# Two-layer decoder with Mamba blocks, cross-attention and ternary feed-forward

A Trainium2 kernel in raw Bass, and a series of changes to it. Each change is traced through the code, then its result is given.

After a setup that loads and ternarises weights, five engines each run their own instruction stream over B = 4 sequences. In every round of the loop an engine interleaves, step by step, phase a of sequence b (the first Mamba block with its scan) and phase r of sequence b - 1 (cross-attention, feed-forward, the second Mamba block, then attention and feed-forward again). Most activations stay in SBUF buffers such as `xcur`, `res` and `work`; matmuls go to the PSUM tensors `G`, `Y` and `R`. A `Signal` turns a sequence number and a position into a semaphore threshold, and `Links` counts marked instructions of one engine so that the same engine can wait for them. At the end of a round each engine drains and adds one to `round_done`, and no engine starts the next round before all five have done so.

## The inputs

The reference program's inputs, by name, type and shape:

~~~text
x: float32 [4, 512, 256]
ctx_1024: float32 [4, 64, 256]
mask_SxS2_bk0: bool [512, 64]
L0_attn_norm_w: float32 [256]
L0_attn_in_proj_w: float32 [1024, 256]
L0_attn_conv_w: float32 [512, 4]
L0_attn_conv_b: float32 [512]
L0_attn_x_proj_w: float32 [48, 512]
L0_attn_dt_proj_w: float32 [512, 16]
L0_attn_dt_proj_b: float32 [512]
L0_attn_A_log: float32 [512, 16]
L0_attn_Dp: float32 [512]
L0_attn_out_proj_w: float32 [256, 512]
L0_xattn_Wq: float32 [256, 256]
L0_xattn_Wk: float32 [256, 256]
L0_xattn_Wv: float32 [256, 256]
L0_xattn_Wo: float32 [256, 256]
L0_ffn_w_gate: float32 [1024, 256]
L0_ffn_w_up: float32 [1024, 256]
L0_ffn_w_down: float32 [256, 1024]
L1_attn_in_proj_w: float32 [768, 256]
L1_attn_conv_w: float32 [512, 1, 4]
L1_attn_conv_b: float32 [512]
L1_attn_x_proj_w: float32 [128, 512]
L1_attn_dt_proj_w: float32 [512, 512]
L1_attn_dt_proj_b: float32 [512]
L1_attn_A_log: float32 [512, 64]
L1_attn_D: float32 [512]
L1_attn_out_proj_w: float32 [256, 512]
L1_xattn_fm_w: float32 [16, 16]
L1_xattn_fm_b: float32 [16]
L1_xattn_fc_w: float32 [256, 512]
L1_xattn_fc_b: float32 [256]
L1_ffn_ln1_g: float32 [256]
L1_ffn_ln1_b: float32 [256]
L1_ffn_w1: float32 [1024, 256]
L1_ffn_b1: float32 [1024]
L1_ffn_ln2_g: float32 [1024]
L1_ffn_ln2_b: float32 [1024]
L1_ffn_w2: float32 [256, 1024]
L1_ffn_b2: float32 [256]
~~~

## The kernel

This version passes the check below. Parts that the changes do not touch are left out, as marked.

~~~python
import numpy as np
import concourse.bass as bass
from concourse import mybir
from contextlib import ExitStack
P = 128
B, S, D = 4, 512, 256
T = S // P
KD = D // P
E = 512
J = E // P
N = 16
R_DT = 16
DBL = R_DT + 2 * N
TAPS = 4
PAD = TAPS - 1
CTX = 64
HD = 16
HPB = P // HD
PAIRS = HPB // 2
VW = 2 * HD + 1
FF = 1024
KF = FF // P
HALF = FF // 2
NG = 8
SCAN_STEPS = (N // NG) * J * (NG // 2)
MAGIC = 12582912.0
LN2 = 0.6931471805599453
LP_LEAD = -0.008539197696065145
LP_ROOT = 2.485816
LP_PAIRS = ((0.94338271, 1.19595692 ** 2), (-0.41215137, 1.89275996 ** 2), (-1.86992382, 1.38354564 ** 2))
LP_GAIN = -LP_LEAD
class Signal:
    def __init__(self, sem, per):
        self.sem, self.per = sem, per
    def at(self, b, k=None):
        return b * self.per + (self.per if k is None else k)
class Links:
    def __init__(self, eng, signal, b):
        self.eng, self.signal, self.b, self.n = eng, signal, b, 0
    def mark(self, ins):
        ins.then_inc(self.signal.sem, 1)
        self.n += 1
        return self.n
    def wait(self, mark):
        self.eng.wait_ge(self.signal.sem, self.signal.at(self.b, mark))
    def link(self, ins):
        self.wait(self.mark(ins))
    def done(self, what):
        assert self.n == self.signal.per, (what, self.n, self.signal.per)
def decoder(nc, w, out, scratch):
    fp32, bf16, u8 = mybir.dt.float32, mybir.dt.bfloat16, mybir.dt.uint8
    ALU, ACT, AX = mybir.AluOpType, mybir.ActivationFunctionType, mybir.AxisListType
    es = ExitStack()
    with es:
        def sb(name, shape, dt=fp32):
            return es.enter_context(nc.sbuf_tensor(name, shape, dt))
        def signal(name, per=1):
            return Signal(es.enter_context(nc.semaphore(name)), per)
        ident = sb("ident", [P, P])
        ident_h = sb("ident_h", [P, P], bf16)
        head_of = sb("head_of", [P, HPB])
        pair_rows = sb("pair_rows", [HPB, PAIRS, P])
        eye_h = sb("eye_h", [CTX, HPB * CTX], bf16)
        ones = sb("ones", [P, P])
        neg_half = sb("neg_half", [P, T])
# ... lines 66 to 85 left out
        TERN = ("gate", "up", "down", "w1", "w2")
# ... lines 87 to 110 left out
        WORK = 8448
# ... lines 112 to 114 left out
        def part(at, n, dt=fp32, rows=P):
            v = work[0:rows, at:at + n]
            return v if dt is fp32 else v.bitcast(dt)
# ... lines 118 to 129 left out
        def oT(k):
            return oT_b[:, k, :] if k < KD else xrT[:, k - KD, :]
# ... lines 132 to 145 left out
        statt, mvt, rst = sb("statt", [P, 2, 6]), sb("mvt", [P, T, 2]), sb("rst", [P, 2, T])
        stage = [work[:, 0:2048], work[:, 2048:4096], work[:, 4096:6144],
                 u[:, :, :].rearrange("p j s -> p (j s)"), delta[:, :, :].rearrange("p j s -> p (j s)")]
        eye_stage = zs[0:CTX, 0, :]
        maskT_8 = zs[0:CTX, 1, :].bitcast(u8)[:, 0:S]
        mask_8 = zs[:, 2, :].bitcast(u8)[:, 0:T * CTX].rearrange("p (t c) -> p t c", t=T)
        def blocks_of(name):
            return w[name].rearrange("(k p) n -> p k n", p=P)
        LOAD_LIST = [(ident[:], w["ident"]), (head_of[:], w["head_of"]), (pair_rows[:], w["pair_rows"]), (eye_stage, w["eye"]),
                     (maskT_8, w["maskT"]), (mask_8, w["mask"].rearrange("(t p) c -> p t c", p=P)),
                     (w_x0[:], blocks_of("x0T")), (w_dt0[:], w["dt0T"]), (w_out0[:], blocks_of("out0T")),
                     (wq[:], blocks_of("WqT")), (wk[:], blocks_of("WkT")), (wv[:], blocks_of("WvT")), (wo[:], blocks_of("WoT")),
                     (w_in1[:], blocks_of("in1T")), (w_dt1[:], blocks_of("dt1T")), (w_out1[:], blocks_of("out1T")),
                     (w_fc[:], blocks_of("fcT")), (cols[:, 0:23], w["cols"][:, 0:23]), (cols[:, 24:56], w["cols"][:, 23:55]),
                     (bias_rows[0:1, :], w["bias_rows"][0:1, :]), (bias_rows[32:33, :], w["bias_rows"][1:2, :]),
                     (a_neg[:], blocks_of("A_log"))]
        LOAD_LIST += [(dst[:], w[n].partition_broadcast(P)) for dst, n in
                      ((ln1_g, "ln1_g"), (ln1_b, "ln1_b"), (b2, "b2"), (b1, "b1"), (ln2_g, "ln2_g"), (ln2_b, "ln2_b"))]
        LOADS = len(LOAD_LIST)
        G = es.enter_context(nc.psum_tensor("G", [P, 4, S], fp32))
        Y = es.enter_context(nc.psum_tensor("Y", [P, S], fp32))
        R = [es.enter_context(nc.psum_tensor(f"R{i}", [P, S], fp32)) for i in range(3)]
        ld_weights, ld_raw, ld_fm = (Signal(es.enter_context(nc.semaphore(n)), 16) for n in ("ld_weights", "ld_raw", "ld_fm"))
        fm_zero, set_link, w_sums, w_total, a_exp, set_done = (
            signal(n) for n in ("fm_zero", "set_link", "w_sums", "w_total", "a_exp", "set_done"))
        passed = signal("passed")
        round_done = signal("round_done", 5)
        a_v, a_a, a_g = signal("a_vector_link", 22), signal("a_scalar_link", 2), signal("a_gpsimd_link", 2)
        r_v, r_g = signal("r_vector_link", 142), signal("r_gpsimd_link", 15)
        ld_x, ld_win, ld_res, st_bc = signal("ld_x", 16), signal("ld_win", 16), signal("ld_res", 16), signal("st_bc", 16)
        ld_bc = [signal(f"ld_bc{i}", 16 * (N // NG)) for i in range(NG)]
        sq_ready, rms_ready, xs_ready, pads_zero = (signal(n) for n in ("sq_ready", "rms_ready", "xs_ready", "pads_zero"))
        xT_ps, xT_ready = signal("xT_ps", KD), signal("xT_ready", KD)
        in_ps, xi_ready, zth_ready, zs_ready = signal("in_ps", 2 * J), signal("xi_ready", J), signal("zth_ready", J), signal("zs_ready", J)
        conv_ready, xth_ready, xc_ready = signal("conv_ready", J), signal("xth_ready", J), signal("xc_ready", J)
        dbl_ps, dbl_ready, dt_ps, v_ready = signal("dbl_ps"), signal("dbl_ready"), signal("dt_ps", J), signal("v_ready", J)
        w_ready, lp_square, lp_used = signal("w_ready", 2), signal("lp_square", 6), signal("lp_used", 6)
        delta_ready, u_ready, skip_ready = signal("delta_ready", 2), signal("u_ready", 2), signal("skip_ready")
# ... lines 184 to 189 left out
        q_ps, q_ready, kv_ps, kf_ready = signal("q_ps", 2 * KD), signal("q_ready", 2 * KD), signal("kv_ps", 2), signal("kf_ready", 2)
        vbd_zero, vbd_ready, kbd_ready = signal("vbd_zero", 2), signal("vbd_ready", 2), signal("kbd_ready", 2 * KD)
        lg_ps, mx_ready, mt_ps, nmt_ready = signal("lg_ps", 16), signal("mx_ready", 16), signal("mt_ps", 4), signal("nmt_ready", 4)
        st_ps, pt_ready, av_ps, o_ready = (signal(n, 16) for n in ("st_ps", "pt_ready", "av_ps", "o_ready"))
        ot_ps, oT_ready, proj_ps, at_sum = signal("ot_ps", 6), signal("oT_ready", 6), signal("proj_ps", 8), signal("at_sum", 8)
        mv_ready, rs_ready, ln_ready = signal("mv_ready", 6), signal("rs_ready", 6), signal("ln_ready", 6)
        xq_ready, xqt_ps, xqT_ready = signal("xq_ready", 2), signal("xqt_ps", 2), signal("xqT_ready", 2)
        up_ps, gth_ready, up_used = signal("up_ps", 16), signal("gth_ready", 8), signal("up_used", 16)
        hq_ready, hqt_ps, hqT_ready, down_ps, ff_sum = (signal(n, 8) for n in ("hq_ready", "hqt_ps", "hqT_ready", "down_ps", "ff_sum"))
        gelu_ready, mvt_ready, rst_ready, hn_ready, hl_ready = (signal(n, T) for n in ("gelu_ready", "mvt_ready", "rst_ready", "hn_ready", "hl_ready"))
        xln_ready, xb_ready, pads1_zero = signal("xln_ready"), signal("xb_ready"), signal("pads1_zero")
        u_ps, ui_ready, uc_ready, v1_ps, th1_ready, y1_ready, out1_ps, m_sum = (
            signal(n, J) for n in ("u_ps", "ui_ready", "uc_ready", "v1_ps", "th1_ready", "y1_ready", "out1_ps", "m_sum"))
        V, A, G_, PE, SP = nc.vector, nc.scalar, nc.gpsimd, nc.tensor, nc.sync
        Gm = G
        def ts(t, n=P):
            return slice(t * n, (t + 1) * n)
        def tensor_setup(pe):
            pe.wait_ge(w_sums.sem, 1)
            PE.matmul(R[0][:, 0:5], ones[:], w_sum, start=True, stop=True).then_inc(w_total.sem, 1)
            pe.wait_ge(set_done.sem, 1)
        def tensor_a(pe, b):
            pe.wait_ge(xs_ready.sem, xs_ready.at(b))
            for k in range(KD):
                for t in range(T):
                    last = PE.transpose(Gm[:, k, ts(t)], xs[:, t, ts(k)], ident[:])
# ... lines 216 to 249 left out
        def tensor_states(pe, b, s):
            group, at = s // 4, s % 4
            pe.wait_ge(prod_ready.sem, prod_ready.at(b, s + 1))
            if at == 0 and group > 0:
                pe.wait_ge(y_taken.sem, y_taken.at(b, group))
            for i in range(2):
                last = PE.matmul(Y[:], ident[:], prod[:, s % 2, i, :], start=at == 0 and i == 0, stop=at == 3 and i == 1)
            last.then_inc(prod_used.sem, 1)
        def tensor_transpose(pe, b, use, src, ready):
            pe.wait_ge(ready.sem, ready.at(b, use[0]))
            for k in range(KD):
                for t in range(T):
                    last = PE.transpose(R[k][:, ts(t)], src[:, t, ts(k)], ident[:])
                last.then_inc(tr_ps.sem, 1)
        def tensor_attention(pe, b, n, src, ready, use):
            blocks, first_block, tr = (KD, 0, 0) if n == 0 else (2 * KD, KD, 2 * KD)
            F = n + 1
# ... lines 267 to 319 left out
                def scores(i):
                    if i >= 2:
                        pe.wait_ge(pt_ready.sem, pt_ready.at(b, g0 + i - 1))
                    bank = R[i % 2 * 2][:]
                    for f in range(F):
                        PE.matmul(bank, kbd[:, f, ts(i)], qf[:, f, m, :], start=f == 0, stop=False)
                    last = PE.matmul(bank, pair_rows[:, i, :], nmt, start=False, stop=n == 1)
                    if n == 0:
                        last = PE.matmul(bank, eye_h[:, 0:P], mbias[:], start=False, stop=True)
                    last.then_inc(st_ps.sem, 1)
# ... lines 330 to 431 left out
        def tensor_r(pe, b):
            yield from tensor_attention(pe, b, 0, x1, x1_ready, (1,))
            yield from tensor_ff(pe, b, 0)
            yield from tensor_mamba(pe, b)
            yield from tensor_attention(pe, b, 1, xcur, ln_ready, (3,))
            yield
            yield
            yield from tensor_ff(pe, b, 1)
        def scalar_setup(act):
            act.wait_ge(ld_weights.sem, LOADS * 16)
            A.activation(a_neg[:, :, :], a_neg[:, :, :], ACT.Exp).then_inc(a_exp.sem, 1)
            act.wait_ge(set_done.sem, 1)
        def scalar_a(act, b):
            act.wait_ge(ld_x.sem, ld_x.at(b))
# ... lines 446 to 507 left out
        def scalar_transpose(act, b, use):
            for k in range(KD):
                act.wait_ge(tr_ps.sem, tr_ps.at(b, KD * use + k + 1))
                A.activation(xrT[:, k, :], R[k][:], ACT.Copy).then_inc(tr_ready.sem, 1)
        def scalar_attention(act, b, n):
# ... lines 513 to 531 left out
            last.then_inc(kf_ready.sem, 1)
            act.wait_ge(vbd_zero.sem, vbd_zero.at(b, n + 1))
            vps = R[1][:, P:P + D].rearrange("p (g h e) -> p g h e", h=2, e=HD)
            for h in range(2):
# ... lines 536 to 604 left out
        def scalar_r(act, b):
            yield from scalar_attention(act, b, 0)
            yield from scalar_ff(act, b, 0)
            yield from scalar_mamba(act, b)
            yield from scalar_attention(act, b, 1)
            yield
            yield
            yield from scalar_ff(act, b, 1)
        def gpsimd_setup(pool):
            G_.memset(fm[:, :], 0.0).then_inc(fm_zero.sem, 1)
            pool.wait_ge(set_done.sem, 1)
        def inverse_root(pool, b, links, out_, var, tmp, n, ready):
            links.link(G_.tensor_tensor(tmp, var, eps[:, 0:n], ALU.add))
            G_.tensor_tensor(out_, tmp, neg_half[:, 0:n], ALU.pow).then_inc(ready.sem, 1)
# ... lines 619 to 652 left out
        def gate_y(pool, b, j):
            pool.wait_ge(y_taken.sem, y_taken.at(b, J + j + 1))
            G_.tensor_tensor(yacc[:, j, :], yacc[:, j, :], zs[:, j, :], ALU.mult).then_inc(y_gated.sem, 1)
        def gpsimd_norm(pool, b, links, use):
            pool.wait_ge(mv_ready.sem, mv_ready.at(b, use + 1))
            inverse_root(pool, b, links, rs_r[:, 1, :], mv_r[:, :, 1], rs_r[:, 0, :], T, rs_ready)
        def gpsimd_r(pool, b):
# ... lines 660 to 681 left out
            yield
            pool.wait_ge(ln_ready.sem, ln_ready.at(b, 5))
            links.link(G_.tensor_tensor(xln[:, :, :], xln[:, :, :], ln1_g[:, :].unsqueeze(1).to_broadcast([P, T, D]), ALU.mult))
            G_.tensor_tensor(xln[:, :, :], xln[:, :, :], ln1_b[:, :].unsqueeze(1).to_broadcast([P, T, D]), ALU.add).then_inc(xln_ready.sem, 1)
            G_.tensor_tensor(res[:, :, :], xcur[:, :, :], b2[:, :].unsqueeze(1).to_broadcast([P, T, D]), ALU.add).then_inc(xb_ready.sem, 1)
            yield
            yield
# ... lines 689 to 702 left out
        def vector_setup(dve):
            n = [0]
            def link(ins):
                n[0] += 1
                ins.then_inc(set_link.sem, 1)
                dve.wait_ge(set_link.sem, n[0])
            V.memset(ones[:], 1.0)
            V.memset(neg_half[:], -0.5)
            V.memset(eps[:], 1e-5)
            V.memset(decay[:], 0.9)
            for q, (a, _) in enumerate(LP_PAIRS):
                V.memset(lp_bias[:, q:q + 1], a * (LP_GAIN ** 0.5 if q == 0 else 1.0))
            dve.wait_ge(ld_weights.sem, LOADS * 16)
# ... lines 716 to 727 left out
            dve.wait_ge(ld_raw.sem, 5 * 16)
            for i, raw in enumerate(stage):
                last = V.tensor_reduce(w_sum[:, i:i + 1], raw, AX.X, ALU.add, apply_absolute_value=True)
            last.then_inc(w_sums.sem, 1)
            dve.wait_ge(w_total.sem, 1)
            link(V.tensor_scalar(w_mean, R[0][:, 0:5], 1.0 / (D * FF), 1e-5, ALU.mult, ALU.max))
            link(V.reciprocal(w_inv, w_mean))
            for i, raw in enumerate(stage):
                link(V.tensor_scalar(raw, raw, w_inv[:, i:i + 1], 1.0, ALU.mult, ALU.min))
                link(V.tensor_scalar(raw, raw, -1.0, MAGIC, ALU.max, ALU.add))
                last = V.tensor_scalar(tern[i][:], raw, MAGIC, None, ALU.subtract)
            link(last)
            V.memset(mx, 0.0).then_inc(set_done.sem, 1)
        def vector_norm_stats(dve, links, src, marks, stat, mv, ready):
            made = []
            for t in range(T):
                links.wait(marks[t])
                made.append(links.mark(V.bn_stats(stat[:, t, :], src[:, t, :])))
            links.wait(made[-1])
            dve.sem_inc(passed.sem, 1)
            for t in range(T):
                last = V.bn_aggr(mv[:, t, :], stat[:, t, :])
            last.then_inc(ready.sem, 1)
        def vector_norm_apply(dve, dst, src, mv, rs, ready):
            for t in range(T):
                last = V.tensor_scalar(dst[:, t, :], src[:, t, :], mv[:, t, 0:1], rs[:, 1, t:t + 1], ALU.subtract, ALU.mult)
            last.then_inc(ready.sem, 1)
        def vector_a(dve, b, with_r):
            links = Links(dve, a_v, b)
            V.memset(xi[:, :, 0:PAD], 0.0).then_inc(pads_zero.sem, 1)
            dve.wait_ge(pads_zero.sem, pads_zero.at(b))
            yield
            marks = [None] * J
            for tap in range(TAPS):
                for j in range(J):
                    weight, src = conv_w0[:, j * TAPS + tap:j * TAPS + tap + 1], xi[:, j, tap:tap + S]
                    if tap == 0:
                        dve.wait_ge(xi_ready.sem, xi_ready.at(b, j + 1))
                        ins = V.tensor_scalar(xc[:, j, :], src, weight, conv_b0[:, j:j + 1], ALU.mult, ALU.add)
                    else:
                        links.wait(marks[j])
                        ins = V.scalar_tensor_tensor(xc[:, j, :], src, weight, xc[:, j, :], ALU.mult, ALU.add)
                    if tap < TAPS - 1:
                        marks[j] = links.mark(ins)
                    else:
                        ins.then_inc(conv_ready.sem, 1)
            yield
            for j in range(J):
# ... lines 776 to 782 left out
            for h in range(2):
                half = slice(2 * h, 2 * h + 2)
                dve.wait_ge(w_ready.sem, w_ready.at(b, h + 1))
                links.link(V.scalar_tensor_tensor(delta[:, half, :], yacc[:, half, :], -LP_ROOT, yacc[:, half, :], ALU.add, ALU.mult))
                for q, (_, c) in enumerate(LP_PAIRS):
                    n = 3 * h + q
                    dve.wait_ge(lp_square.sem, lp_square.at(b, n + 1))
# ... lines 790 to 815 left out
            for t in range(T):
                dve.wait_ge(out0_ps.sem, out0_ps.at(b, t + 1))
                marks.append(links.mark(V.scalar_tensor_tensor(x1[:, t, :], xres[:, t, :], 2.0, Gm[:, t, 0:D], ALU.mult, ALU.add)))
            vector_norm_stats(dve, links, x1, marks, stat_a, mv_a, mv_a_ready)
            yield
# ... lines 821 to 824 left out
        def times_c(dve, b, s):
            slot = s % 4 * 2
            dve.wait_ge(h_ready.sem, h_ready.at(b, s + 1))
            if s == 0:
                dve.wait_ge(skip_ready.sem, skip_ready.at(b))
                dve.wait_ge(u_ready.sem, u_ready.at(b))
            if s >= 2:
                dve.wait_ge(prod_used.sem, prod_used.at(b, s - 1))
            V.tensor_tensor(prod[:, s % 2, :, :], Gm[:, s % 2 * 2:s % 2 * 2 + 2, :], bc[:, slot:slot + 2, 1, :], ALU.mult).then_inc(prod_ready.sem, 1)
        def take_y(dve, b, group):
            j = group % J
            dve.wait_ge(prod_used.sem, prod_used.at(b, 4 * group + 4))
            if group >= J:
                dve.wait_ge(y_taken.sem, y_taken.at(b, group - J + 1))
            V.tensor_tensor(yacc[:, j, :], yacc[:, j, :], Y[:], ALU.add).then_inc(y_taken.sem, 1)
        def vector_attention(dve, b, n, src, links, use):
            F, W = n + 1, HD * (n + 1)
            yield
            yield
            for h in range(2):
                own, other = vbd[CTX * h:CTX * h + CTX, :, h, :], vbd[CTX * h:CTX * h + CTX, :, 1 - h, :]
                V.memset(other, 0.0)
                if n == 0:
                    V.memset(own[:, :, HD:2 * HD], 0.0)
                last = V.memset(own[:, :, 2 * HD:], 1.0)
            last.then_inc(vbd_zero.sem, 1)
            for m in range(KD):
                if m == 0:
                    dve.wait_ge(kf_ready.sem, kf_ready.at(b, n + 1))
                else:
                    dve.wait_ge(st_ps.sem, st_ps.at(b, 8 * n + 4))
                for f in range(F):
                    last = V.tensor_tensor(kbd[:, f, :].rearrange("p (h c) -> p h c", c=CTX),
                                           kf[:, f, m:m + 1, :].to_broadcast([P, HPB, CTX]),
                                           head_of[:, :].unsqueeze(2).to_broadcast([P, HPB, CTX]), ALU.mult)
                last.then_inc(kbd_ready.sem, 1)
                if m == 0:
                    yield
                for t in range(T):
                    g = 8 * n + 4 * m + t
                    dve.wait_ge(lg_ps.sem, lg_ps.at(b, g + 1))
                    V.tensor_reduce(mx[:, t, :], R[t % 2 * 2][:].rearrange("p (h c) -> p h c", c=CTX), AX.X, ALU.max, negate=True).then_inc(mx_ready.sem, 1)
                yield
                yield
                for i in range(PAIRS):
                    g = 8 * n + 4 * m + i
                    dve.wait_ge(av_ps.sem, av_ps.at(b, g + 1))
                    av = R[1][:, 0:T * 2 * VW].rearrange("p (t h e) -> p t h e", t=T, h=2)
                    links.link(V.reciprocal(rden[:, g % 2, :, :], av[:, :, :, 2 * HD]))
                    if n == 0:
                        links.link(V.tensor_tensor(rden[:, g % 2, :, :], rden[:, g % 2, :, :], any_key[:, :].unsqueeze(2).to_broadcast([P, T, 2]), ALU.mult))
                    if (n == 0 and m == 1 and i == 0) or (n == 1 and i % 2 == 0 and (m, i) != (0, 0)):
                        dve.wait_ge(ot_ps.sem, ot_ps.at(b, 1 if n == 0 else KD + 2 * m + i // 2))
                    at = 2 * W * (i if n == 0 else i % 2)
                    V.tensor_tensor(o[:, :, at:at + 2 * W].rearrange("p t (h e) -> p t h e", h=2), av[:, :, :, 0:W],
                                    rden[:, g % 2, :, :].unsqueeze(3).to_broadcast([P, T, 2, W]), ALU.mult).then_inc(o_ready.sem, 1)
                    yield
            for t in range(T):
                dve.wait_ge(proj_ps.sem, proj_ps.at(b, T * n + t + 1))
                V.tensor_tensor(res[:, t, :], src[:, t, :], R[t % 2 * 2][:, 0:D], ALU.add).then_inc(at_sum.sem, 1)
            dve.wait_ge(at_sum.sem, at_sum.at(b, T * n + T))
            norm_stats_r(dve, b, links, res, use)
            yield
            dve.wait_ge(rs_ready.sem, rs_ready.at(b, use + 1))
            vector_norm_apply(dve, xcur, res, mv_r, rs_r, ln_ready)
            yield
        def norm_stats_r(dve, b, links, src, use):
            made = [links.mark(V.bn_stats(stat_r[:, t, :], src[:, t, :])) for t in range(T)]
            links.wait(made[-1])
            dve.sem_inc(passed.sem, 1)
            for t in range(T):
                last = V.bn_aggr(mv_r[:, t, :], stat_r[:, t, :])
            last.then_inc(mv_ready.sem, 1)
        def vector_mamba(dve, b, links):
            V.memset(up[:, :, 0:PAD], 0.0).then_inc(pads1_zero.sem, 1)
            yield
            dve.wait_ge(pads1_zero.sem, pads1_zero.at(b))
            for pair in range(J // 2):
                marks = {}
                for tap in range(TAPS):
                    for j in (2 * pair, 2 * pair + 1):
                        weight, src = conv_w1[:, j * TAPS + tap:j * TAPS + tap + 1], up[:, j % 2, tap:tap + S]
                        if tap == 0:
                            dve.wait_ge(ui_ready.sem, ui_ready.at(b, j + 1))
                            ins = V.tensor_scalar(uc[:, j, :], src, weight, conv_b1[:, j:j + 1], ALU.mult, ALU.add)
                        else:
                            links.wait(marks[j])
                            ins = V.scalar_tensor_tensor(uc[:, j, :], src, weight, uc[:, j, :], ALU.mult, ALU.add)
                        if tap < TAPS - 1:
                            marks[j] = links.mark(ins)
                        else:
                            ins.then_inc(uc_ready.sem, 1)
                yield
            for j in range(J):
                dve.wait_ge(th1_ready.sem, th1_ready.at(b, j + 1))
                links.link(V.scalar_tensor_tensor(gy[:, j, :], th1[:, j % 2, :], 3.0, uc[:, j, :], ALU.add, ALU.mult))
                V.tensor_tensor_scan(gy[:, j, :], decay[:].to_broadcast([P, S]), gy[:, j, :], 0.0, ALU.mult, ALU.add).then_inc(y1_ready.sem, 1)
            yield
            for t in range(T):
                dve.wait_ge(out1_ps.sem, out1_ps.at(b, t + 1))
                V.tensor_tensor(res[:, t, :], xcur[:, t, :], R[t % 2][:, 0:D], ALU.add).then_inc(m_sum.sem, 1)
            dve.wait_ge(m_sum.sem, m_sum.at(b))
            norm_stats_r(dve, b, links, res, 2)
            yield
            dve.wait_ge(rs_ready.sem, rs_ready.at(b, 3))
            vector_norm_apply(dve, xcur, res, mv_r, rs_r, ln_ready)
            yield
        def quant_scale(links, s, cols_, src, axis_t):
            c = cols_
            links.link(V.tensor_reduce(s[:, 0, c], src, AX.X, ALU.max, apply_absolute_value=True))
            links.link(V.tensor_scalar(s[:, 1, c], s[:, 0, c], 1e-5, None, ALU.max))
            links.link(V.reciprocal(s[:, 2, c], s[:, 1, c]))
            return links.mark(V.tensor_scalar(s[:, 3, c], s[:, 2, c], 127.0, None, ALU.mult))
        def vector_ff(dve, b, n, links):
            src = xcur if n == 0 else xln
            if n == 1:
                dve.wait_ge(xln_ready.sem, xln_ready.at(b))
            else:
                dve.wait_ge(ln_ready.sem, ln_ready.at(b, 1))
            ready = quant_scale(links, sc, slice(0, T), src[:, :, :], True)
            if n == 0:
                a = links.mark(V.tensor_scalar(sc[:, 4, :], sc[:, 1, :], w_mean[:, 0:1], 0.5 / 127, ALU.mult, ALU.mult))
                links.link(V.tensor_scalar(sc[:, 5, :], sc[:, 1, :], w_mean[:, 1:2], 1.0 / 127, ALU.mult, ALU.mult))
                links.link(V.tensor_tensor(sc[:, 5, :], sc[:, 5, :], sc[:, 4, :], ALU.mult))
            else:
                links.link(V.tensor_scalar(sc[:, 4, :], sc[:, 1, :], w_mean[:, 3:4], 1.0 / 127, ALU.mult, ALU.mult))
            links.wait(ready)
            for t in range(T):
                last = V.tensor_scalar(xw[:, t, :], src[:, t, :], sc[:, 3, t:t + 1], MAGIC, ALU.mult, ALU.add)
            links.link(last)
            V.tensor_scalar(xq[:, :, :], xw[:, :, :], MAGIC, None, ALU.subtract).then_inc(xq_ready.sem, 1)
            yield
            for t in range(T + 1):
                r = t % 2
                if t < T:
# ... lines 960 to 963 left out
                            dve.wait_ge(gth_ready.sem, gth_ready.at(b, 2 * t + h + 1))
                            links.link(V.scalar_tensor_tensor(hb, hb, 1.0, R[0][:], ALU.add, ALU.mult))
                            V.scalar_tensor_tensor(hb, R[1][:], sc[:, 5, t:t + 1], hb, ALU.mult, ALU.mult).then_inc(up_used.sem, 1)
                        else:
                            dve.wait_ge(up_ps.sem, up_ps.at(b, step + 1))
                            V.scalar_tensor_tensor(hb, R[h][:], sc[:, 4, t:t + 1], b1[:, ts(h, HALF)], ALU.mult, ALU.add).then_inc(up_used.sem, 1)
                    if n == 0:
                        dve.wait_ge(up_used.sem, up_used.at(b, 2 * t + 2))
                    else:
                        dve.wait_ge(gelu_ready.sem, gelu_ready.at(b, t + 1))
                        for h in range(2):
                            links.link(V.bn_stats(statt[:, h, :], hbuf[:, r, ts(h, HALF)]))
                        dve.sem_inc(passed.sem, 1)
                        V.bn_aggr(mvt[:, t, :], statt[:, :, :].rearrange("p h c -> p (h c)")).then_inc(mvt_ready.sem, 1)
                        dve.wait_ge(rst_ready.sem, rst_ready.at(b, t + 1))
                        V.tensor_scalar(hbuf[:, r, :], hbuf[:, r, :], mvt[:, t, 0:1], rst[:, 1, t:t + 1], ALU.subtract, ALU.mult).then_inc(hn_ready.sem, 1)
                        dve.wait_ge(hl_ready.sem, hl_ready.at(b, t + 1))
                    links.wait(quant_scale(links, sh, slice(t, t + 1), hbuf[:, r, :], False))
                    links.mark(V.tensor_scalar(sh[:, 4, t:t + 1], sh[:, 1, t:t + 1], w_mean[:, 2 + 2 * n:3 + 2 * n], 1.0 / 127, ALU.mult, ALU.mult))
                    links.link(V.tensor_scalar(hbuf[:, r, :], hbuf[:, r, :], sh[:, 3, t:t + 1], MAGIC, ALU.mult, ALU.add))
                    if T * n + t >= 2:
                        dve.wait_ge(hqt_ps.sem, hqt_ps.at(b, T * n + t - 1))
                    V.tensor_scalar(hq[:, r, :], hbuf[:, r, :], MAGIC, None, ALU.subtract).then_inc(hq_ready.sem, 1)
                yield
                yield
                if t > 0:
                    d = t - 1
                    dve.wait_ge(down_ps.sem, down_ps.at(b, T * n + d + 1))
                    if n == 1 and d == 0:
                        dve.wait_ge(xb_ready.sem, xb_ready.at(b))
                    V.scalar_tensor_tensor(res[:, d, :], R[2][:, 0:D], sh[:, 4, d:d + 1], (xcur if n == 0 else res)[:, d, :],
                                           ALU.mult, ALU.add).then_inc(ff_sum.sem, 1)
                yield
# ... lines 997 to 1000 left out
            dve.wait_ge(rs_ready.sem, rs_ready.at(b, use + 1))
            vector_norm_apply(dve, xcur, res, mv_r, rs_r, ln_ready)
            yield
        def vector_r(dve, b):
# ... lines 1005 to 1008 left out
            yield from vector_mamba(dve, b, links)
            yield from vector_attention(dve, b, 1, xcur, links, 3)
            dve.wait_ge(ln_ready.sem, ln_ready.at(b, 4))
            norm_stats_r(dve, b, links, xcur, 4)
            yield
            dve.wait_ge(rs_ready.sem, rs_ready.at(b, 5))
# ... lines 1015 to 1018 left out
        def sync_setup(sp):
            for dst, src in LOAD_LIST:
                sp.dma_start(dst, src).then_inc(ld_weights.sem, 16)
            for raw, name in zip(stage, TERN):
                sp.dma_start(raw.rearrange("p (k f) -> p k f", k=w[name].shape[0] // P), w[name].rearrange("(k p) f -> p k f", p=P)).then_inc(ld_raw.sem, 16)
            sp.wait_ge(fm_zero.sem, 1)
            for h in range(HPB):
                sp.dma_start(fm[HD * h:HD * h + HD, HD * h:HD * h + HD], w["fm_wT"]).then_inc(ld_fm.sem, 16)
            sp.wait_ge(ld_fm.sem, HPB * 16)
            sp.wait_ge(set_done.sem, 1)
        def tokens(dram, b):
            return dram[bass.ds(b, 1), :, :].rearrange("b (t p) d -> p (b t) d", p=P)
        def sync_a(sp, b):
            sp.dma_start(xin, tokens(w["x"], b)).then_inc(ld_x.sem, 16)
# ... lines 1033 to 1049 left out
                if s < SCAN_STEPS:
                    yield
            sp.wait_ge(da_ready.sem, da_ready.at(b))
            sp.wait_ge(dbu_ready.sem, dbu_ready.at(b))
            sp.dma_start(xres, tokens(w["x"], b)).then_inc(ld_res.sem, 16)
            yield
            yield
        def load_bc(sp, n):
            sp.dma_start(bc[:, n % NG, :, :], scratch[:, n, :].partition_broadcast(P)).then_inc(ld_bc[n % NG].sem, 16)
        def sync_r(sp, b):
            for k in range(2):
                sp.dma_start(ctxT[:, :, ts(k, CTX)], w["ctxT"][bass.ds(b, 1), :, :].rearrange("b (k p) c -> p (b k) c", p=P)).then_inc(ld_ctx.sem, 16)
            for _ in range(R_STEPS - 1):
                yield
            sp.wait_ge(ln_ready.sem, ln_ready.at(b, 6))
            sp.dma_start(tokens(out, b), xcur[:, :, :]).then_inc(st_out.sem, 16)
            sp.wait_ge(st_out.sem, st_out.at(b))
            sp.sem_inc(passed.sem, 1)
            yield
        ATT = 3 + 2 * (2 + PAIRS) + 2
        FFS = 1 + 3 * (T + 1) + 2
        R_STEPS = ATT + FFS + 6 + ATT + 2 + FFS
        A_STEPS = 5 + SCAN_STEPS + 2
        def both(a, r):
            done = 0
            for s in range(A_STEPS):
                next(a)
                while done < (s + 1) * R_STEPS // A_STEPS:
                    next(r)
                    done += 1
            assert next(a, None) is None and next(r, None) is None
        def alone(steps, n):
            k = sum(1 for _ in steps)
            assert k == n, (k, n)
        def run(eng, phase_a, phase_r):
            def close():
                eng.drain().then_inc(round_done.sem, 1)
            alone(phase_a(eng, 0, False), A_STEPS)
            close()
            with eng.Fori(1, B) as b:
                eng.wait_ge(round_done.sem, round_done.at(b, 0))
                both(phase_a(eng, b, True), phase_r(eng, b - 1))
                close()
            eng.wait_ge(round_done.sem, 5 * B)
            alone(phase_r(eng, B - 1), R_STEPS)
        block = es.enter_context(nc.Block())
        @block.sync
        def _(sp):
            sync_setup(sp)
            run(sp, lambda e, b, r: sync_a(e, b), sync_r)
        @block.gpsimd
        def _(pool):
            gpsimd_setup(pool)
            run(pool, lambda e, b, r: gpsimd_a(e, b), gpsimd_r)
        @block.scalar
        def _(act):
            scalar_setup(act)
            run(act, lambda e, b, r: scalar_a(e, b), scalar_r)
        @block.vector
        def _(dve):
            vector_setup(dve)
            run(dve, vector_a, vector_r)
        @block.tensor
        def _(pe):
            tensor_setup(pe)
            run(pe, lambda e, b, r: tensor_a(e, b), tensor_r)
def constants():
    head_of = (np.arange(P)[:, None] // HD == np.arange(HPB)[None, :]).astype(np.float32)
    pair_rows = np.zeros((HPB, PAIRS, P), np.float32)
    for i in range(PAIRS):
        pair_rows[2 * i, i, :CTX] = 1
        pair_rows[2 * i + 1, i, CTX:] = 1
    return {"ident": np.eye(P, dtype=np.float32), "head_of": head_of, "pair_rows": pair_rows,
            "eye": np.tile(np.eye(CTX, dtype=np.float32), (1, HPB))}
def lay_out(v):
    def column(x):
        return x.reshape(-1, P).T
    def taps(x):
        return x.reshape(J, P, TAPS).transpose(1, 0, 2).reshape(P, J * TAPS)
    return {
        "x": v["x"], "ctxT": v["ctx_1024"].transpose(0, 2, 1), "mask": v["mask_SxS2_bk0"],
        "maskT": v["mask_SxS2_bk0"].T,
        "in0T": v["L0_attn_in_proj_w"].T, "x0T": v["L0_attn_x_proj_w"].T, "dt0T": v["L0_attn_dt_proj_w"].T,
        "out0T": v["L0_attn_out_proj_w"].T, "A_log": v["L0_attn_A_log"],
        "WqT": v["L0_xattn_Wq"].T, "WkT": v["L0_xattn_Wk"].T, "WvT": v["L0_xattn_Wv"].T, "WoT": v["L0_xattn_Wo"].T,
        "gate": v["L0_ffn_w_gate"].T, "up": v["L0_ffn_w_up"].T, "down": v["L0_ffn_w_down"].T,
        "in1T": v["L1_attn_in_proj_w"].T, "dt1T": v["L1_attn_dt_proj_w"].T, "out1T": v["L1_attn_out_proj_w"].T,
        "fm_wT": v["L1_xattn_fm_w"].T, "fcT": v["L1_xattn_fc_w"].T, "w1": v["L1_ffn_w1"].T, "w2": v["L1_ffn_w2"].T,
        "ln1_g": v["L1_ffn_ln1_g"], "ln1_b": v["L1_ffn_ln1_b"], "b1": v["L1_ffn_b1"],
        "ln2_g": v["L1_ffn_ln2_g"], "ln2_b": v["L1_ffn_ln2_b"], "b2": v["L1_ffn_b2"],
        "bias_rows": np.stack([np.tile(v["L1_xattn_fm_b"], D // HD), v["L1_xattn_fc_b"]]),
        "cols": np.concatenate([
            column(v["L0_attn_norm_w"]), column(v["L0_attn_conv_b"]), column(v["L0_attn_dt_proj_b"]), column(v["L0_attn_Dp"]),
            column(v["L1_attn_conv_b"]), column(v["L1_attn_dt_proj_b"]), column(np.tile(v["L1_xattn_fm_b"], HPB)),
            taps(v["L0_attn_conv_w"]), taps(v["L1_attn_conv_w"].reshape(E, TAPS))], axis=1),
    }
def kernel(**inputs):
    import concourse.bacc as bacc
    from concourse.bass_utils import run_bass_kernel_spmd
    nc = bacc.Bacc("TRN2", target_bir_lowering=False, num_devices=1)
    arrays, w = {}, {}
    for name, a in {**lay_out({k: np.asarray(a) for k, a in inputs.items()}), **constants()}.items():
        arrays[name + "_in"] = a = np.ascontiguousarray(a)
        w[name] = nc.dram_tensor(name + "_in", a.shape, mybir.dt.from_np(a.dtype), kind="ExternalInput").ap()
    out = nc.dram_tensor("out", (B, S, D), mybir.dt.float32, kind="ExternalOutput").ap()
    scratch = nc.dram_tensor("bc_rows", (2, N, S), mybir.dt.float32, kind="Internal").ap()
    decoder(nc, w, out, scratch)
    return run_bass_kernel_spmd(nc, [arrays], core_ids=[0]).results[0]["out"]
~~~

## The check

Each version is built for the chip and then run in the instruction-level simulator with its race detector on. The run must end, and the outputs must be finite and agree with the reference within bounds. A version can fail by a data race (a PSUM bank conflict among them), a semaphore race, a deadlock, NaN or inf, wrong values, a read of memory that it has not written, or a refusal by the build. The simulator fills memory that was never written with NaN and refuses most reads of bytes that still belong to an earlier tile.

## Change 1, to the kernel above

~~~diff
--- before.py
+++ after.py
@@ -168,7 +168,6 @@
         ld_weights, ld_raw, ld_fm = (Signal(es.enter_context(nc.semaphore(n)), 16) for n in ("ld_weights", "ld_raw", "ld_fm"))
         fm_zero, set_link, w_sums, w_total, a_exp, set_done = (
             signal(n) for n in ("fm_zero", "set_link", "w_sums", "w_total", "a_exp", "set_done"))
-        passed = signal("passed")
         round_done = signal("round_done", 5)
         a_v, a_a, a_g = signal("a_vector_link", 22), signal("a_scalar_link", 2), signal("a_gpsimd_link", 2)
         r_v, r_g = signal("r_vector_link", 142), signal("r_gpsimd_link", 15)
@@ -743,9 +742,9 @@
             for t in range(T):
                 links.wait(marks[t])
                 made.append(links.mark(V.bn_stats(stat[:, t, :], src[:, t, :])))
-            links.wait(made[-1])
-            dve.sem_inc(passed.sem, 1)
-            for t in range(T):
+            for t in range(T):
+                links.wait(made[t])
+                dve.wait_ge(set_done.sem, 1)
                 last = V.bn_aggr(mv[:, t, :], stat[:, t, :])
             last.then_inc(ready.sem, 1)
         def vector_norm_apply(dve, dst, src, mv, rs, ready):
@@ -841,13 +840,8 @@
             F, W = n + 1, HD * (n + 1)
             yield
             yield
-            for h in range(2):
-                own, other = vbd[CTX * h:CTX * h + CTX, :, h, :], vbd[CTX * h:CTX * h + CTX, :, 1 - h, :]
-                V.memset(other, 0.0)
-                if n == 0:
-                    V.memset(own[:, :, HD:2 * HD], 0.0)
-                last = V.memset(own[:, :, 2 * HD:], 1.0)
-            last.then_inc(vbd_zero.sem, 1)
+            V.memset(vbd[:, :, :, 0:2 * HD], 0.0)
+            V.memset(vbd[:, :, :, 2 * HD], 1.0).then_inc(vbd_zero.sem, 1)
             for m in range(KD):
                 if m == 0:
                     dve.wait_ge(kf_ready.sem, kf_ready.at(b, n + 1))
@@ -890,9 +884,9 @@
             yield
         def norm_stats_r(dve, b, links, src, use):
             made = [links.mark(V.bn_stats(stat_r[:, t, :], src[:, t, :])) for t in range(T)]
-            links.wait(made[-1])
-            dve.sem_inc(passed.sem, 1)
-            for t in range(T):
+            for t in range(T):
+                links.wait(made[t])
+                dve.wait_ge(set_done.sem, 1)
                 last = V.bn_aggr(mv_r[:, t, :], stat_r[:, t, :])
             last.then_inc(mv_ready.sem, 1)
         def vector_mamba(dve, b, links):
@@ -973,7 +967,7 @@
                         dve.wait_ge(gelu_ready.sem, gelu_ready.at(b, t + 1))
                         for h in range(2):
                             links.link(V.bn_stats(statt[:, h, :], hbuf[:, r, ts(h, HALF)]))
-                        dve.sem_inc(passed.sem, 1)
+                        dve.wait_ge(set_done.sem, 1)
                         V.bn_aggr(mvt[:, t, :], statt[:, :, :].rearrange("p h c -> p (h c)")).then_inc(mvt_ready.sem, 1)
                         dve.wait_ge(rst_ready.sem, rst_ready.at(b, t + 1))
                         V.tensor_scalar(hbuf[:, r, :], hbuf[:, r, :], mvt[:, t, 0:1], rst[:, 1, t:t + 1], ALU.subtract, ALU.mult).then_inc(hn_ready.sem, 1)
@@ -1064,7 +1058,7 @@
             sp.wait_ge(ln_ready.sem, ln_ready.at(b, 6))
             sp.dma_start(tokens(out, b), xcur[:, :, :]).then_inc(st_out.sem, 16)
             sp.wait_ge(st_out.sem, st_out.at(b))
-            sp.sem_inc(passed.sem, 1)
+            sp.wait_ge(set_done.sem, 1)
             yield
         ATT = 3 + 2 * (2 + PAIRS) + 2
         FFS = 1 + 3 * (T + 1) + 2
@@ -1127,8 +1121,8 @@
     def taps(x):
         return x.reshape(J, P, TAPS).transpose(1, 0, 2).reshape(P, J * TAPS)
     return {
-        "x": v["x"], "ctxT": v["ctx_1024"].transpose(0, 2, 1), "mask": v["mask_SxS2_bk0"],
-        "maskT": v["mask_SxS2_bk0"].T,
+        "x": v["x"], "ctxT": v["ctx_1024"].transpose(0, 2, 1), "mask": v["mask_SxS2_bk0"].view(np.uint8),
+        "maskT": v["mask_SxS2_bk0"].T.copy().view(np.uint8),
         "in0T": v["L0_attn_in_proj_w"].T, "x0T": v["L0_attn_x_proj_w"].T, "dt0T": v["L0_attn_dt_proj_w"].T,
         "out0T": v["L0_attn_out_proj_w"].T, "A_log": v["L0_attn_A_log"],
         "WqT": v["L0_xattn_Wq"].T, "WkT": v["L0_xattn_Wk"].T, "WvT": v["L0_xattn_Wv"].T, "WoT": v["L0_xattn_Wo"].T,
~~~

This change sets up `vbd` with two whole-partition memsets, replaces `passed` increments with `set_done` waits, waits per tile before `bn_aggr`, and passes the masks as uint8 views. Two things are to be checked: whether column `2 * HD` of `vbd` holds the values that each head's denominator needs, and whether every `bn_aggr` starts only after the `bn_stats` it reads has completed.

`kbd[:, f, ts(i)]` gives a score bank 128 output partitions, and `pair_rows[2 * i, i, :CTX] = 1` with its partner line puts one head on partitions 0–63 and the other on 64–127. `vbd` follows this split: per pair it has two slots h of VW = 33 columns. A matmul sums over partitions, and `rden` is the reciprocal of `av[:, :, :, 2 * HD]`, so column 32 of slot h has to be one on that head's 64 rows and zero on the other 64. `V.memset(vbd[:, :, :, 2 * HD], 1.0)` writes one on all 128 rows of both slots, and the zero memset covers columns 0 to 31 only. Each denominator adds up the weights of both heads of the pair.

In both norm helpers `links.wait(made[t])` stands before `bn_aggr` number t on a strict FIFO engine, and `vector_ff` waits for each `bn_stats` through `links.link`. `set_done` reaches 1 in setup. That ordering holds.

The numerators still come from one head's rows, so `o` is divided by a sum that includes another head, in both attention layers, and the outputs are wrong.

Verdict: it gives wrong values.

Result: the version gave wrong values.

~~~text
output 0 (4, 512, 256): relative error 3.911e-01 (under 2e-2 is asked for); farthest at (0, 111, 242): -1.1702402830123901 for 1.7444729804992676
~~~

## Change 2, to the kernel above

~~~diff
--- before.py
+++ after.py
@@ -168,7 +168,6 @@
         ld_weights, ld_raw, ld_fm = (Signal(es.enter_context(nc.semaphore(n)), 16) for n in ("ld_weights", "ld_raw", "ld_fm"))
         fm_zero, set_link, w_sums, w_total, a_exp, set_done = (
             signal(n) for n in ("fm_zero", "set_link", "w_sums", "w_total", "a_exp", "set_done"))
-        passed = signal("passed")
         round_done = signal("round_done", 5)
         a_v, a_a, a_g = signal("a_vector_link", 22), signal("a_scalar_link", 2), signal("a_gpsimd_link", 2)
         r_v, r_g = signal("r_vector_link", 142), signal("r_gpsimd_link", 15)
@@ -743,9 +742,9 @@
             for t in range(T):
                 links.wait(marks[t])
                 made.append(links.mark(V.bn_stats(stat[:, t, :], src[:, t, :])))
-            links.wait(made[-1])
-            dve.sem_inc(passed.sem, 1)
-            for t in range(T):
+            for t in range(T):
+                links.wait(made[t])
+                dve.wait_ge(set_done.sem, 1)
                 last = V.bn_aggr(mv[:, t, :], stat[:, t, :])
             last.then_inc(ready.sem, 1)
         def vector_norm_apply(dve, dst, src, mv, rs, ready):
@@ -841,13 +840,8 @@
             F, W = n + 1, HD * (n + 1)
             yield
             yield
-            for h in range(2):
-                own, other = vbd[CTX * h:CTX * h + CTX, :, h, :], vbd[CTX * h:CTX * h + CTX, :, 1 - h, :]
-                V.memset(other, 0.0)
-                if n == 0:
-                    V.memset(own[:, :, HD:2 * HD], 0.0)
-                last = V.memset(own[:, :, 2 * HD:], 1.0)
-            last.then_inc(vbd_zero.sem, 1)
+            V.memset(vbd[:, :, :, :], 0.0)
+            V.memset(vbd[:, :, :, 2 * HD], 1.0).then_inc(vbd_zero.sem, 1)
             for m in range(KD):
                 if m == 0:
                     dve.wait_ge(kf_ready.sem, kf_ready.at(b, n + 1))
@@ -890,9 +884,9 @@
             yield
         def norm_stats_r(dve, b, links, src, use):
             made = [links.mark(V.bn_stats(stat_r[:, t, :], src[:, t, :])) for t in range(T)]
-            links.wait(made[-1])
-            dve.sem_inc(passed.sem, 1)
-            for t in range(T):
+            for t in range(T):
+                links.wait(made[t])
+                dve.wait_ge(set_done.sem, 1)
                 last = V.bn_aggr(mv_r[:, t, :], stat_r[:, t, :])
             last.then_inc(mv_ready.sem, 1)
         def vector_mamba(dve, b, links):
@@ -973,7 +967,7 @@
                         dve.wait_ge(gelu_ready.sem, gelu_ready.at(b, t + 1))
                         for h in range(2):
                             links.link(V.bn_stats(statt[:, h, :], hbuf[:, r, ts(h, HALF)]))
-                        dve.sem_inc(passed.sem, 1)
+                        dve.wait_ge(set_done.sem, 1)
                         V.bn_aggr(mvt[:, t, :], statt[:, :, :].rearrange("p h c -> p (h c)")).then_inc(mvt_ready.sem, 1)
                         dve.wait_ge(rst_ready.sem, rst_ready.at(b, t + 1))
                         V.tensor_scalar(hbuf[:, r, :], hbuf[:, r, :], mvt[:, t, 0:1], rst[:, 1, t:t + 1], ALU.subtract, ALU.mult).then_inc(hn_ready.sem, 1)
@@ -1064,7 +1058,7 @@
             sp.wait_ge(ln_ready.sem, ln_ready.at(b, 6))
             sp.dma_start(tokens(out, b), xcur[:, :, :]).then_inc(st_out.sem, 16)
             sp.wait_ge(st_out.sem, st_out.at(b))
-            sp.sem_inc(passed.sem, 1)
+            sp.wait_ge(set_done.sem, 1)
             yield
         ATT = 3 + 2 * (2 + PAIRS) + 2
         FFS = 1 + 3 * (T + 1) + 2
@@ -1127,8 +1121,8 @@
     def taps(x):
         return x.reshape(J, P, TAPS).transpose(1, 0, 2).reshape(P, J * TAPS)
     return {
-        "x": v["x"], "ctxT": v["ctx_1024"].transpose(0, 2, 1), "mask": v["mask_SxS2_bk0"],
-        "maskT": v["mask_SxS2_bk0"].T,
+        "x": v["x"], "ctxT": v["ctx_1024"].transpose(0, 2, 1), "mask": v["mask_SxS2_bk0"].view(np.uint8),
+        "maskT": v["mask_SxS2_bk0"].T.copy().view(np.uint8),
         "in0T": v["L0_attn_in_proj_w"].T, "x0T": v["L0_attn_x_proj_w"].T, "dt0T": v["L0_attn_dt_proj_w"].T,
         "out0T": v["L0_attn_out_proj_w"].T, "A_log": v["L0_attn_A_log"],
         "WqT": v["L0_xattn_Wq"].T, "WkT": v["L0_xattn_Wk"].T, "WvT": v["L0_xattn_Wv"].T, "WoT": v["L0_xattn_Wo"].T,
~~~

This change zeroes all of `vbd`, then sets its column `2 * HD` to one; it also replaces `passed` increments with `set_done` waits, waits per tile before `bn_aggr`, and passes uint8 mask views. Two things are to be checked: whether the two overlapping `vbd` memsets are ordered as the race detector requires, and whether column `2 * HD` is right for both heads' rows.

`V.memset(vbd[:, :, :, :], 0.0)` writes all VW = 33 columns of every slot on 128 partitions and carries no increment. The next instruction of the vector engine, `V.memset(vbd[:, :, :, 2 * HD], 1.0)`, writes column 32 of every slot again. The result needs zero first and one second on the same bytes. No `wait_ge` stands between the two lines, and with no increment on the first there is nothing to wait for; `vbd_zero` rides on the second and serves the scalar engine. Standing next to each other in one queue is not completion: the flush between vector operations is only a gap between starts. The second write to `vbd` is unordered against the first, and the race detector stops there.

The column is also wrong. `pair_rows` splits a score bank into 64 rows per head, while column 32 becomes one on all 128 rows of both slots, so each denominator would sum two heads. That fault appears only when finished outputs are compared; the race is raised when the second memset executes, so it is met first.

Verdict: it fails with a data race.

Result: the version failed with a data race.

~~~text
RaceCondition: Single-core race (core 0)
WRITE(work) without proper synchronization with prior op WRITE(work) which is DVE instruction #214, but this WRITE is only synchronized with DVE instructions through #209.
Prior Instruction I-2092 : DVE Memset out=[dt.float32@work_set+4352:[[8448, 128], [1, 528]]] mode=Const constant=0 
Current Instruction I-2093 : DVE Memset out=[dt.float32@work_set+4384:[[8448, 128], [33, 16]]] mode=Const constant=1065353216  update:S[vbd_zero]++1
~~~

## Change 3, to the kernel above

~~~diff
--- before.py
+++ after.py
@@ -35,18 +35,18 @@
     def at(self, b, k=None):
         return b * self.per + (self.per if k is None else k)
 class Links:
-    def __init__(self, eng, signal, b):
-        self.eng, self.signal, self.b, self.n = eng, signal, b, 0
+    def __init__(self, eng, steps, b):
+        self.eng, self.steps, self.b, self.n = eng, steps, b, 0
     def mark(self, ins):
-        ins.then_inc(self.signal.sem, 1)
+        ins.then_inc(self.steps.sem, 1)
         self.n += 1
         return self.n
     def wait(self, mark):
-        self.eng.wait_ge(self.signal.sem, self.signal.at(self.b, mark))
+        self.eng.wait_ge(self.steps.sem, self.steps.at(self.b, mark))
     def link(self, ins):
         self.wait(self.mark(ins))
     def done(self, what):
-        assert self.n == self.signal.per, (what, self.n, self.signal.per)
+        assert self.n == self.steps.per, (what, self.n, self.steps.per)
 def decoder(nc, w, out, scratch):
     fp32, bf16, u8 = mybir.dt.float32, mybir.dt.bfloat16, mybir.dt.uint8
     ALU, ACT, AX = mybir.AluOpType, mybir.ActivationFunctionType, mybir.AxisListType
@@ -890,9 +890,8 @@
             yield
         def norm_stats_r(dve, b, links, src, use):
             made = [links.mark(V.bn_stats(stat_r[:, t, :], src[:, t, :])) for t in range(T)]
-            links.wait(made[-1])
-            dve.sem_inc(passed.sem, 1)
-            for t in range(T):
+            for t in range(T):
+                links.wait(made[t])
                 last = V.bn_aggr(mv_r[:, t, :], stat_r[:, t, :])
             last.then_inc(mv_ready.sem, 1)
         def vector_mamba(dve, b, links):
~~~

This change renames the `signal` attribute of `Links` to `steps`, and in `norm_stats_r` replaces one wait and the `passed` increment with a wait on `made[t]` before each `bn_aggr`. Two things are to be checked: whether each `bn_aggr` reads `stat_r[:, t, :]` only after its `bn_stats` has completed, and whether every use of the renamed attribute follows the rename.

`norm_stats_r` issues T = 4 `bn_stats`, and `links.mark` attaches one increment to each, so `made` holds four successive counts. `bn_aggr` number t reads only `stat_r[:, t, :]`, and the line above it waits for `made[t]`. The Trainium skill, "TensorE: Matmul & The Clock Gate", states that the vector queue is strict FIFO and that only TensorE reorders, so count `made[t]` is reached by the increment of `bn_stats` t, on its completion. Each slice is written before it is read. The fourth `bn_aggr` still carries `mv_ready`, and the call still makes four marks, so the total that `done` asserts is unchanged. The dropped `sem_inc` touched neither `stat_r` nor `mv_r`.

`__init__` now stores `self.steps`. `mark` uses `self.steps.sem`, `wait` uses `self.steps.sem` and `self.steps.at`, and `done` uses `self.steps.per` in both positions. The printed construction, `Links(dve, a_v, b)`, passes its arguments by position, and callers use `mark`, `wait` and `link`. The function `signal` inside `decoder` is a separate name. Every printed use follows the rename.

Verdict: it passes the check.

Result: the version passed the check.

## Change 4, to the kernel above

~~~diff
--- before.py
+++ after.py
@@ -168,7 +168,6 @@
         ld_weights, ld_raw, ld_fm = (Signal(es.enter_context(nc.semaphore(n)), 16) for n in ("ld_weights", "ld_raw", "ld_fm"))
         fm_zero, set_link, w_sums, w_total, a_exp, set_done = (
             signal(n) for n in ("fm_zero", "set_link", "w_sums", "w_total", "a_exp", "set_done"))
-        passed = signal("passed")
         round_done = signal("round_done", 5)
         a_v, a_a, a_g = signal("a_vector_link", 22), signal("a_scalar_link", 2), signal("a_gpsimd_link", 2)
         r_v, r_g = signal("r_vector_link", 142), signal("r_gpsimd_link", 15)
@@ -743,9 +742,8 @@
             for t in range(T):
                 links.wait(marks[t])
                 made.append(links.mark(V.bn_stats(stat[:, t, :], src[:, t, :])))
-            links.wait(made[-1])
-            dve.sem_inc(passed.sem, 1)
-            for t in range(T):
+            for t in range(T):
+                links.wait(made[t])
                 last = V.bn_aggr(mv[:, t, :], stat[:, t, :])
             last.then_inc(ready.sem, 1)
         def vector_norm_apply(dve, dst, src, mv, rs, ready):
@@ -890,9 +888,9 @@
             yield
         def norm_stats_r(dve, b, links, src, use):
             made = [links.mark(V.bn_stats(stat_r[:, t, :], src[:, t, :])) for t in range(T)]
-            links.wait(made[-1])
-            dve.sem_inc(passed.sem, 1)
-            for t in range(T):
+            for t in range(T):
+                links.wait(made[t])
+                dve.wait_ge(set_done.sem, 1)
                 last = V.bn_aggr(mv_r[:, t, :], stat_r[:, t, :])
             last.then_inc(mv_ready.sem, 1)
         def vector_mamba(dve, b, links):
@@ -973,7 +971,7 @@
                         dve.wait_ge(gelu_ready.sem, gelu_ready.at(b, t + 1))
                         for h in range(2):
                             links.link(V.bn_stats(statt[:, h, :], hbuf[:, r, ts(h, HALF)]))
-                        dve.sem_inc(passed.sem, 1)
+                        dve.wait_ge(set_done.sem, 1)
                         V.bn_aggr(mvt[:, t, :], statt[:, :, :].rearrange("p h c -> p (h c)")).then_inc(mvt_ready.sem, 1)
                         dve.wait_ge(rst_ready.sem, rst_ready.at(b, t + 1))
                         V.tensor_scalar(hbuf[:, r, :], hbuf[:, r, :], mvt[:, t, 0:1], rst[:, 1, t:t + 1], ALU.subtract, ALU.mult).then_inc(hn_ready.sem, 1)
@@ -1064,7 +1062,7 @@
             sp.wait_ge(ln_ready.sem, ln_ready.at(b, 6))
             sp.dma_start(tokens(out, b), xcur[:, :, :]).then_inc(st_out.sem, 16)
             sp.wait_ge(st_out.sem, st_out.at(b))
-            sp.sem_inc(passed.sem, 1)
+            sp.wait_ge(set_done.sem, 1)
             yield
         ATT = 3 + 2 * (2 + PAIRS) + 2
         FFS = 1 + 3 * (T + 1) + 2
@@ -1127,8 +1125,8 @@
     def taps(x):
         return x.reshape(J, P, TAPS).transpose(1, 0, 2).reshape(P, J * TAPS)
     return {
-        "x": v["x"], "ctxT": v["ctx_1024"].transpose(0, 2, 1), "mask": v["mask_SxS2_bk0"],
-        "maskT": v["mask_SxS2_bk0"].T,
+        "x": v["x"], "ctxT": v["ctx_1024"].transpose(0, 2, 1), "mask": v["mask_SxS2_bk0"].view(np.uint8),
+        "maskT": v["mask_SxS2_bk0"].T.copy().view(np.uint8),
         "in0T": v["L0_attn_in_proj_w"].T, "x0T": v["L0_attn_x_proj_w"].T, "dt0T": v["L0_attn_dt_proj_w"].T,
         "out0T": v["L0_attn_out_proj_w"].T, "A_log": v["L0_attn_A_log"],
         "WqT": v["L0_xattn_Wq"].T, "WkT": v["L0_xattn_Wk"].T, "WvT": v["L0_xattn_Wv"].T, "WoT": v["L0_xattn_Wo"].T,
~~~

This change removes `passed`, waits on `made[t]` before each `bn_aggr` of the two norm helpers, puts `set_done` waits where the increments stood except in `vector_norm_stats`, and passes the masks as uint8 views. Two things are to be checked: whether each `bn_aggr` in `vector_norm_stats` is ordered after the `bn_stats` that writes its `stat` slice, and whether the viewed masks keep the shape and bytes that `maskT_8` and `mask_8` expect.

`vector_norm_stats` marks four `bn_stats`, so `made` holds four successive counts of the link signal. `bn_aggr` number t reads `stat[:, t, :]`, and `links.wait(made[t])` stands directly before it. The vector queue is strict FIFO and an attached increment fires on completion, so reaching `made[t]` means that `bn_stats` t has written its slice. Four marks per call leave the link total alone. Where `set_done` waits replace increments, the threshold is 1: `V.memset(mx, 0.0).then_inc(set_done.sem, 1)` closes `vector_setup`, and `sync_setup` already waits for it, so none of them blocks.

`maskT_8` takes 64 × 512 bytes and `mask_8` takes 128 × 4 × 64. The kernel above loads the unviewed arrays into these tiles from the SP queue, and the Trainium skill, "DMA: Bandwidth & Descriptors", allows a casting DMA from GpSimd only, so an element is one byte. `.view(np.uint8)` on one-byte elements keeps the last axis, 64 for `mask`. `.T.copy()` makes the transposed array contiguous, and its view keeps 64 × 512. Shapes and bytes match.

Verdict: it passes the check.

Result: the version passed the check.

## Change 5, on top of change 3

~~~diff
--- before.py
+++ after.py
@@ -890,8 +890,9 @@
             yield
         def norm_stats_r(dve, b, links, src, use):
             made = [links.mark(V.bn_stats(stat_r[:, t, :], src[:, t, :])) for t in range(T)]
-            for t in range(T):
-                links.wait(made[t])
+            links.wait(made[-1])
+            dve.sem_inc(passed.sem, 1)
+            for t in range(T):
                 last = V.bn_aggr(mv_r[:, t, :], stat_r[:, t, :])
             last.then_inc(mv_ready.sem, 1)
         def vector_mamba(dve, b, links):
@@ -1063,7 +1064,6 @@
             sp.wait_ge(ln_ready.sem, ln_ready.at(b, 6))
             sp.dma_start(tokens(out, b), xcur[:, :, :]).then_inc(st_out.sem, 16)
             sp.wait_ge(st_out.sem, st_out.at(b))
-            sp.sem_inc(passed.sem, 1)
             yield
         ATT = 3 + 2 * (2 + PAIRS) + 2
         FFS = 1 + 3 * (T + 1) + 2
@@ -1126,8 +1126,8 @@
     def taps(x):
         return x.reshape(J, P, TAPS).transpose(1, 0, 2).reshape(P, J * TAPS)
     return {
-        "x": v["x"], "ctxT": v["ctx_1024"].transpose(0, 2, 1), "mask": v["mask_SxS2_bk0"],
-        "maskT": v["mask_SxS2_bk0"].T,
+        "x": v["x"], "ctxT": v["ctx_1024"].transpose(0, 2, 1), "mask": v["mask_SxS2_bk0"].view(np.uint8),
+        "maskT": v["mask_SxS2_bk0"].T.copy().view(np.uint8),
         "in0T": v["L0_attn_in_proj_w"].T, "x0T": v["L0_attn_x_proj_w"].T, "dt0T": v["L0_attn_dt_proj_w"].T,
         "out0T": v["L0_attn_out_proj_w"].T, "A_log": v["L0_attn_A_log"],
         "WqT": v["L0_xattn_Wq"].T, "WkT": v["L0_xattn_Wk"].T, "WvT": v["L0_xattn_Wv"].T, "WoT": v["L0_xattn_Wo"].T,
~~~

This change restores the single wait and `passed` increment in `norm_stats_r`, removes the `passed` increment after the `st_out` wait in `sync_r`, and passes the masks as uint8 views. Two things are to be checked: whether the `st_out` wait still orders the output store's read of `xcur` before later writes, and whether the wait on `made[-1]` covers all four `bn_stats` that the `bn_aggr` loop reads.

`sync_r` issues the output store after `ln_ready.at(b, 6)`, the sixth of the six norm increments of a sequence, and then `sp.wait_ge(st_out.sem, st_out.at(b))` holds SP until the store has completed, which includes its read of `xcur`. SP reaches `close()` after that wait, where `eng.drain().then_inc(round_done.sem, 1)` adds its one of five. The next round begins on every engine with `round_done.at(b, 0)`, which is 5 × b, so the vector engine cannot write `xcur` for the next sequence before SP's increment. The removed `sem_inc` came after the wait and was no part of this chain.

In `norm_stats_r` the four `bn_stats` make four marks and `made[-1]` is the last count. No later mark is issued before `links.wait(made[-1])`, so the count can be reached only with all four increments in. Every `stat_r` slice is written before the `bn_aggr` loop starts.

The masks are one-byte elements, loaded by SP without a cast; the uint8 view keeps their shapes 512 × 64 and 64 × 512.

Verdict: it passes the check.

Result: the version passed the check.

## Change 6, on top of change 3

~~~diff
--- before.py
+++ after.py
@@ -890,8 +890,9 @@
             yield
         def norm_stats_r(dve, b, links, src, use):
             made = [links.mark(V.bn_stats(stat_r[:, t, :], src[:, t, :])) for t in range(T)]
-            for t in range(T):
-                links.wait(made[t])
+            links.wait(made[-1])
+            dve.sem_inc(passed.sem, 1)
+            for t in range(T):
                 last = V.bn_aggr(mv_r[:, t, :], stat_r[:, t, :])
             last.then_inc(mv_ready.sem, 1)
         def vector_mamba(dve, b, links):
@@ -938,8 +939,6 @@
             src = xcur if n == 0 else xln
             if n == 1:
                 dve.wait_ge(xln_ready.sem, xln_ready.at(b))
-            else:
-                dve.wait_ge(ln_ready.sem, ln_ready.at(b, 1))
             ready = quant_scale(links, sc, slice(0, T), src[:, :, :], True)
             if n == 0:
                 a = links.mark(V.tensor_scalar(sc[:, 4, :], sc[:, 1, :], w_mean[:, 0:1], 0.5 / 127, ALU.mult, ALU.mult))
~~~

This change restores the single wait and `passed` increment in `norm_stats_r`, and removes the `ln_ready` wait that `vector_ff` makes when `n == 0`. Two things are to be checked: whether the wait on `made[-1]` covers every `stat_r` slice that `bn_aggr` reads, and whether the writes of `xcur` by `vector_norm_apply` have completed before `quant_scale` reads `xcur`.

`norm_stats_r` makes four marks, and no later mark is issued before `links.wait(made[-1])`, so that count needs all four `bn_stats` to have completed. Every `stat_r` slice is covered, and the `passed` increment touches no data.

`vector_attention` with n = 0 ends in `vector_norm_apply(dve, xcur, res, mv_r, rs_r, ln_ready)`: four `V.tensor_scalar` write `xcur[:, t, :]`, and only the last carries an increment, on `ln_ready`. None has a link mark. `vector_ff` with n = 0 then sets `src = xcur`, and `quant_scale` opens with a `V.tensor_reduce` over all 4 × 256 columns. Its `links.link` waits after the reduce, not before. The waits ahead of it in this chain, for `made[-1]` and `rs_ready`, both precede the four writes, and the `yield` between issues nothing: with R_STEPS = 78 and A_STEPS = 39, `both` takes steps 17 and 18 of phase r back to back. With the `ln_ready` wait gone, the reduce reads `xcur` unordered against those writes: a data race. The Trainium skill, "VectorE: DVE Perf Modes", says that the flush between vector operations does not make such a read safe, so a chip can also read stale columns.

Verdict: it fails with a data race.

Result: the version failed with a data race.

~~~text
RaceCondition: Single-core race (core 0)
READ(xcur) without proper synchronization with prior op WRITE(xcur) which is DVE instruction #295, but this READ is only synchronized with DVE instructions through #291.
Prior Instruction I-2356 : DVE TensorScalarPtr wait:S[rs_ready]>=R[DVE_tmp_2263] out=[dt.float32@xcur_set:[[1024, 128], [1, 256]]] in=[dt.float32@work_set:[[8448, 128], [1, 256]], dt.float32@mv_r_set:[[8, 128], [1, 1]], dt.float32@rs_r_set+4:[[8, 128], [1, 1]]] op0=AluOpType.subtract reverse0=False op1=AluOpType.mult reverse1=False apply_transpose=False is_tensor_scalar_addr=False is_scalar_tensor_tensor=False is_tensor_tensor_scan=False negate_second_output=False 
[cut]
~~~
